# A change to a kernel

A Trainium2 kernel in raw Bass. Each change is traced through the code before it is run; then its result is given, and at the end why.

## The inputs

From the reference program:

~~~python
kernel_name = 'mk_gnn_resnorm_d1_gnn_r32_0fced4'
_drawn_inputs = setup_inputs
def setup_inputs(seed: int=0):
    np.random.seed(seed)
    _w = jnp.asarray
    def _rec_inputs():
        import jax
        import jax.numpy as jnp
        _gk = jax.random.key(seed)
        x = -6.415e-05 + 1 * jax.random.normal(jax.random.fold_in(_gk, 1), (625, 512), jnp.float32)
        _s = jax.random.randint(jax.random.fold_in(_gk, 2), (10000,), 0, 625, jnp.int32)
        _d = jax.random.randint(jax.random.fold_in(_gk, 3), (10000,), 0, 625, jnp.int32)
        _loop = jnp.arange(625, dtype=jnp.int32)
        src = jnp.concatenate([_s, _d, _loop])
        dst = jnp.concatenate([_d, _s, _loop])
        _o = jnp.argsort(dst, stable=True)
        src = src[_o]
        dst = dst[_o]
        edge_type_8 = jax.random.randint(jax.random.fold_in(_gk, 12), (20625,), 0, 8, jnp.int32)
        return (x, src, dst, edge_type_8)
    x, src, dst, edge_type_8 = _rec_inputs()
    def _L0_gnn_setup():
        import jax, jax.numpy as jnp
        import numpy as np
        N = 625
        E = 5000
        D = 512
        R = 8
        key = jax.random.key(seed)
        ks = jax.random.split(key, 8)
        inp = {'input': jax.random.normal(ks[0], (N, D), dtype=jnp.float32), 'heads': jax.random.randint(ks[1], (E,), 0, N), 'tails': jax.random.randint(ks[2], (E,), 0, N), 'rel': jax.random.randint(ks[3], (E,), 0, R), 'W_self': jax.random.normal(ks[4], (D, D), dtype=jnp.float32) * 0.03, 'b_self': jnp.zeros((D,), dtype=jnp.float32), 'W_rel': jax.random.normal(ks[5], (2 * R, D, D), dtype=jnp.float32) * 0.03, 'b_rel': jnp.zeros((2 * R, D), dtype=jnp.float32)}
        return inp
    _L0_gnn_all = _L0_gnn_setup()
    _L0_gnn_in = {k: v for k, v in _L0_gnn_all.items() if k in ('W_self', 'b_self', 'W_rel', 'b_rel')}
    del _L0_gnn_all
    return {'x': x, 'src': src, 'dst': dst, 'edge_type_8': edge_type_8, 'L0_gnn_W_self': _L0_gnn_in['W_self'], 'L0_gnn_b_self': _L0_gnn_in['b_self'], 'L0_gnn_W_rel': _L0_gnn_in['W_rel'], 'L0_gnn_b_rel': _L0_gnn_in['b_rel']}
def setup_inputs(seed=0):
    import zlib
    import numpy as np
    out = dict(_drawn_inputs(seed))
    spreads = {'L0_gnn_b_self': (0.0, 0.379), 'L0_gnn_b_rel': (0.0, 0.1)}
    factors = {}
    for name, (base, spread) in spreads.items():
        noise = np.random.default_rng([zlib.crc32(name.encode()), seed]).standard_normal(out[name].shape)
        drawn = base * np.exp(spread * noise) if base else spread * noise
        out[name] = jnp.asarray(drawn.astype(out[name].dtype))
    for name, factor in factors.items():
        out[name] = (out[name] * factor).astype(out[name].dtype)
    return out
~~~

## The kernel

This version passes the check below. Parts that the changes do not touch are left out, as marked.

~~~python
import concourse.bass as bass
from concourse import mybir
from contextlib import ExitStack
N = 625
D = 512
R = 8
E = 20625
P = 128
NB = (N + P - 1) // P
NP = NB * P
KD = D // P
LASTP = N - (NB - 1) * P
EP = 125
ET = E // EP
CH_T = 11
CHUNKS = 16
CH_E = CH_T * EP
CH_S = CH_E + CH_E % 2
CH_BUF = 8
CH_LAG = 2
SCANS = 4
NO_BUCKET = 200.0
TS = 3
TW = 210
HALVES = CAP_T = 2
CAP = CAP_T * P
BUCKETS = R * NB * TS
COLS = BUCKETS * HALVES
MAX_ROUNDS = (E + CAP - 1) // CAP
SINGLES = 2 * R
SLOTS = 10
G1 = 2
G2 = 4
RB = 3
BPP = 28
BATCHES = (G2 - G1) * BPP
ET_R = BATCHES * RB
RING_B = 7
B_MADE = [3, 3, 3, 3, 3, 3, 3, 3, 4, 0]
B_USED = [0, 3, 3, 3, 3, 3, 3, 3, 3, 4]
assert sum(B_MADE) == sum(B_USED) == BPP and G1 * CH_BUF == CHUNKS and CH_BUF + CH_LAG == 2 * NB
GPR = SINGLES * NB
UPR = R * NB
X_SCALE = 2.0
W_SCALE = 32.0
H_SCALE = X_SCALE * W_SCALE
EPS = 1e-5
P2 = [("a", s) if s < 10 else (("h", (s - 10) // 2) if s % 2 == 0 else ("a", 10 + (s - 11) // 2))
      for s in range(20)]
P1C = [s - 3 if 3 <= s < 18 else None for s in range(20)]
A_STEPS = [(kind, hb) for hb in range(NB) for kind in ("A01", "A2", "T")]
def build(nc, x, xt, src, dst, et, w_self, b_self, w, b, out):
    f32, f16, i32 = mybir.dt.float32, mybir.dt.float16, mybir.dt.int32
    ALU = mybir.AluOpType
    ACT = mybir.ActivationFunctionType
    AX = mybir.AxisListType
    ds = bass.ds
    key_row = nc.dram_tensor("key_row", (CHUNKS, EP, CH_T), f16, kind="Internal").ap()
    ctx = ExitStack()
    with ctx:
        def sb(name, shape, dt):
            return ctx.enter_context(nc.sbuf_tensor(name, shape, dt))
        def sem(name):
            return ctx.enter_context(nc.semaphore(name))
        Hb = sb("Hb", [P, SLOTS, NB, 2, D], f16)
        def slot_f32(s, parts=P):
            return Hb[0:parts, s, :, :, :].rearrange("p m h d -> p (m h d)").bitcast(f32)
        x_stage = slot_f32(6).rearrange("p (k n) -> p k n", k=KD)
        bself = slot_f32(5)[:, 0:D]
        xn = slot_f32(6).rearrange("p (m d) -> p m d", m=NB)
# ... lines 71 to 75 left out
        AB = sb("AB", [P, 2, 2, NB * NP], f16)
        A = [AB[:, p, 0, :].rearrange("p (m n) -> p m n", m=NB) for p in range(2)]
        AT = [AB[:, p, 1, :].rearrange("p (m n) -> p m n", m=NB) for p in range(2)]
        AB_flat = AB[:, :, :, :].rearrange("p a b n -> p (a b n)")
        scan = AB_flat[0:BUCKETS, 0:2 * SCANS * CH_S].bitcast(f32).rearrange("p (c e) -> p c e", c=SCANS)[:, :, 0:CH_E]
        RT_W = 2 * P + COLS
        route = AB_flat[0:EP, 0:RING_B * RB * RT_W].rearrange("p (b t w) -> p b t w", b=RING_B, t=RB)
        XT = sb("XT", [P, KD, 2, NP], f16)
        wf = sb("wf", [P, 2, KD * D], f32)
        whl = sb("whl", [P, 2, 2, KD * D], f16)
        bias = sb("bias", [P, 2, D], f32)
# ... lines 87 to 124 left out
        bank = [ctx.enter_context(nc.psum_tensor(f"bank{i}", [P, 512], f32)) for i in range(8)]
        b_rank, b_total, b_heads, b_tails = bank[6], bank[6][:, ET_R:ET_R + BUCKETS], bank[7], bank[5]
        b_h2, b_a = bank[5], bank[6]
        b_t = bank[7][:, 0:NP // 2].bitcast(f16).rearrange("p (m n) -> p m n", m=NB)
        edges_in = sem("edges_in")
        x_in = [sem(f"x_in{k}") for k in range(KD)]
        bself_in = sem("bself_in")
        w_in = [sem("w_in0"), sem("w_in1")]
        b_in = [sem("b_in0"), sem("b_in1")]
        key_out = sem("key_out")
        key_in = [sem(f"key_in{c}") for c in range(CH_BUF)]
        xn_in = sem("xn_in")
        out_done = sem("out_done")
        const_done = sem("const_done")
        const_step = sem("const_step")
        x_hi = sem("x_hi")
        x_lo = sem("x_lo")
        w_hi = sem("w_hi")
        w_lo = sem("w_lo")
        small = sem("small")
        key_done = sem("key_done")
        h_mm = sem("h_mm")
        h_t = sem("h_t")
        h_hi = sem("h_hi")
        h_lo = sem("h_lo")
        mask_done = sem("mask_done")
        scan_done = sem("scan_done")
        m_done = sem("m_done")
        rank_mm = sem("rank_mm")
        total_done = sem("total_done")
        total_mm = sem("total_mm")
        round_step = sem("round_step")
        rounds_done = sem("rounds_done")
        rounds_read = sem("rounds_read")
        place_step = sem("place_step")
        route_oh = sem("route_oh")
        route_h = sem("route_h")
        route_t = sem("route_t")
        route_mm = sem("route_mm")
        sorted_done = sem("sorted_done")
        a_oh = sem("a_oh")
# ... lines 166 to 179 left out
        def gate(e):
            e.sem_inc(gates, 1)
        def rounds_loop(e):
            reg = e.alloc_register("rounds")
            e.reg_mov(reg, 1)
            return reg
        @block.sync
        def _(sp):
            for k in range(KD):
                sp.dma_start(x_stage[:, k, :], xt[:, k, :]).then_inc(x_in[k], 16)
                sp.dma_start(wf[:, 1, k * D:(k + 1) * D], w_self[:, k * D:(k + 1) * D]).then_inc(x_in[k], 16)
            sp.dma_start(wf[:, 0, :], w[0, :, :]).then_inc(w_in[0], 16)
            sp.dma_start(bself, b_self.to_broadcast([P, D])).then_inc(bself_in, 16)
            reg = rounds_loop(sp)
            def load_w(S, s, slot):
                sp.wait_ge(w_lo, KD * S)
                sp.dma_start(wf[:, slot, :], w[ds(s, 1), :, :].rearrange("a p n -> (a p) n"))\
                    .then_inc(w_in[slot], 16)
            with sp.Fori(0, reg) as rnd:
                with sp.Fori(0, G1) as it:
# ... lines 200 to 214 left out
                load_w(rnd * SINGLES + SINGLES, 0, 0)
                sp.wait_ge(h_mm, rnd * GPR + GPR + NB)
                sp.dma_start(xn[:, 0:NB - 1, :],
                             x[0:(NB - 1) * P, :].rearrange("(m p) d -> p m d", p=P)).then_inc(xn_in, 16)
                sp.dma_start(xn[0:LASTP, NB - 1, :], x[(NB - 1) * P:N, :]).then_inc(xn_in, 16)
                for m in range(NB):
                    sp.wait_ge(o_done, rnd * NB + m + 1)
                    rows = P if m < NB - 1 else LASTP
                    sp.dma_start(out[m * P:m * P + rows, :], o[0:rows, m, :]).then_inc(out_done, 16)
                sp.wait_ge(rounds_done, rnd + 1)
                gate(sp)
                sp.reg_load(reg, rounds_i[0:1, 0:1])
                sp.sem_inc(rounds_read, 1)
                sp.wait_ge(out_done, rnd * (16 * NB) + 16 * NB + 1)
                gate(sp)
        @block.gpsimd
        def _(pool):
            pool.sem_inc(h_lo, 2)
            pool.sem_inc(m_done, SCANS)
            pool.memset(zero_f[:, :], 0.0).then_inc(const_step, 1)
            pool.memset(key[:, CHUNKS - 1, :], NO_BUCKET).then_inc(pads, 1)
            for a in (head1, tail1):
                pool.memset(a[:, ET:ET_R], 0.0).then_inc(pads, 1)
            pool.sem_inc(out_done, 1)
            iota = nc.gpsimd.iota
            iota(iota0[:, :], [[1, 256]], base=0, channel_multiplier=0,
# ... lines 241 to 245 left out
            iota(thresholds[:, :], [[CAP, MAX_ROUNDS]], base=0, channel_multiplier=0,
                 allow_small_or_imprecise_dtypes=True).then_inc(const_done, 1)
            pool.memset(ones[:, :], 1.0).then_inc(const_done, 1)
            pool.memset(zeros[:, :], 0.0).then_inc(const_done, 1)
            pool.memset(offset[:, :], 0.0).then_inc(const_done, 1)
            pool.memset(ident[:, :], 0.0).then_inc(const_step, 1)
            pool.memset(ident_f[:, :], 0.0).then_inc(const_step, 1)
            pool.wait_ge(const_step, 3)
            for m in (ident, ident_f):
                pool.affine_select(out=m[:, :], in_=m[:, :], compare_op=ALU.not_equal, fill=1.0, base=0,
                                   pattern=[[-1, P]], channel_multiplier=1).then_inc(const_done, 1)
            reg = rounds_loop(pool)
            def low(n, slot, gg, m):
                pool.wait_ge(h_hi, n + 1)
                nc.gpsimd.tensor_tensor(Hb[:, ds(slot, 1), m, 1, :].rearrange("p a d -> p (a d)"),
                                        t[:, gg % 2, :],
                                        Hb[:, ds(slot, 1), m, 0, :].rearrange("p a d -> p (a d)"),
                                        ALU.subtract).then_inc(h_lo, 1)
            with pool.Fori(0, reg) as rnd:
                with pool.Fori(0, G1) as it:
                    for gg in range(2 * NB):
                        if gg < CH_BUF:
                            pool.wait_ge(scan_done, rnd * (CHUNKS + 1) + it * CH_BUF + (gg + 2))
                            nc.gpsimd.tensor_tensor(kbuf[:, gg, :], scan[:, gg % SCANS, :], kbuf[:, gg, :],
                                                    ALU.mult).then_inc(m_done, 1)
                        low(rnd * GPR + it * (2 * NB) + gg, it * 2 + gg // NB, gg, gg % NB)
                with pool.Fori(G1, G2) as it:
                    B = 0
                    for gg in range(2 * NB):
                        for _ in range(B_MADE[gg]):
                            pool.wait_ge(route_oh, rnd * BATCHES + it * BPP + (B + 1 - G1 * BPP))
                            j = it * (BPP * RB) + (B * RB - G1 * BPP * RB)
                            nc.gpsimd.tensor_tensor(
                                route[:, B % RING_B, :, P:2 * P], place[:, B % RING_B, :, :],
                                tail1[:, ds(j, RB)].unsqueeze(2).to_broadcast([EP, RB, P]), ALU.mult)\
                                .then_inc(route_t, 1)
                            B += 1
                        low(rnd * GPR + it * (2 * NB) + gg, it * 2 + gg // NB, gg, gg % NB)
                for gg in range(2 * NB):
                    low(rnd * GPR + G2 * 2 * NB + gg, G2 * 2 + gg // NB, gg, gg % NB)
                with pool.Fori(0, R - SLOTS // 2) as g:
                    for gg in range(2 * NB):
                        low(rnd * GPR + g * (2 * NB) + SLOTS * NB + gg, g * 2 + gg // NB, gg, gg % NB)
                pool.wait_ge(rounds_done, rnd + 1)
                gate(pool)
                pool.reg_load(reg, rounds_i[0:1, 0:1])
                pool.sem_inc(rounds_read, 1)
        @block.scalar
        def _(act):
            act.sem_inc(a_ev, 1)
            act.dma_start(si[:, :], src).then_inc(edges_in, 16)
            act.dma_start(di[:, :], dst).then_inc(edges_in, 16)
            act.dma_start(ei[:, :], et).then_inc(edges_in, 16)
            act.dma_start(bias[:, 0, :], b[0:1, :].to_broadcast([P, D])).then_inc(b_in[0], 16)
            act.wait_ge(const_step, 1)
            nc.scalar.activation(sd[:, 0:1], zero_f[:, :], ACT.Sqrt).then_inc(sd_first, 1)
            def split_w(slot, k):
                nc.scalar.activation(whl[:, slot, 0, k * D:(k + 1) * D], wf[:, slot, k * D:(k + 1) * D],
                                     ACT.Copy, scale=W_SCALE).then_inc(w_hi, 1)
            for k in range(KD):
                act.wait_ge(x_in[k], 32)
                nc.scalar.activation(XT[:, k, 0, :], x_stage[:, k, :], ACT.Copy, scale=X_SCALE)\
                    .then_inc(x_hi, 1)
                nc.scalar.activation(whl[:, 1, 0, k * D:(k + 1) * D], wf[:, 1, k * D:(k + 1) * D], ACT.Copy,
                                     scale=W_SCALE).then_inc(x_hi, 1)
                if k == 1:
                    act.wait_ge(key_done, 1)
                    act.dma_start(key_row.rearrange("c p t -> p c t"), key[:, :, :]).then_inc(key_out, 16)
            act.wait_ge(w_in[0], 16)
            for k in range(KD):
                split_w(0, k)
            reg = rounds_loop(act)
            def next_w(S, s, m, slot, k):
                if k == 0:
                    act.wait_ge(w_in[slot], m * 16 + 16)
                    act.wait_ge(h_mm, NB * S)
                split_w(slot, k)
                if k == KD - 1:
                    act.wait_ge(h_t, NB * S)
                    act.dma_start(bias[:, slot, :], b[ds(s, 1), :].to_broadcast([P, D]))\
                        .then_inc(b_in[slot], 16)
            def high(n, slot, gg, m):
                act.wait_ge(h_t, n + NB + 1)
                nc.scalar.activation(Hb[:, ds(slot, 1), m, 0, :].rearrange("p a d -> p (a d)"),
                                     t[:, gg % 2, :], ACT.Copy).then_inc(h_hi, 1)
            def w_turn(rnd, G, gg):
                if gg < KD:
                    next_w(rnd * SINGLES + G * 2 + 1, G * 2 + 1, rnd * R + G, 1, gg)
                if NB <= gg < NB + KD:
                    next_w(rnd * SINGLES + G * 2 + 2, (G * 2 + 2) % SINGLES, rnd * R + G + 1, 0, gg - NB)
            def unit_step(U, kind, hb, par):
                if kind == "A01":
                    act.wait_ge(a_mm, U * 2 + 4)
                    nc.scalar.activation(A[par][:, hb, 0:2 * TW], b_a[:, 0:2 * TW], ACT.Copy)\
                        .then_inc(a_ev, 1)
                if kind == "A2":
                    act.wait_ge(a_mm, U * 2 + 5)
                    nc.scalar.activation(A[par][:, hb, 2 * TW:3 * TW], b_a[:, 0:TW], ACT.Copy)\
                        .then_inc(a_ev, 1)
            with act.Fori(0, reg) as rnd:
                with act.Fori(0, G1) as G:
                    for gg in range(2 * NB):
                        w_turn(rnd, G, gg)
                        high(rnd * GPR + G * (2 * NB) + gg, G * 2 + gg // NB, gg, gg % NB)
                with act.Fori(G1, G2) as G:
                    B = 0
                    for gg in range(2 * NB):
                        w_turn(rnd, G, gg)
                        for _ in range(B_MADE[gg]):
                            act.wait_ge(route_oh, rnd * BATCHES + G * BPP + (B + 1 - G1 * BPP))
                            for i in range(RB):
                                j = G * (BPP * RB) + (B * RB + i - G1 * BPP * RB)
                                last = nc.scalar.activation(
                                    route[:, B % RING_B, i, 0:P], place[:, B % RING_B, i, :], ACT.Copy,
                                    scale=head1[:, ds(j, 1)])
                            last.then_inc(route_h, 1)
                            B += 1
                        high(rnd * GPR + G * (2 * NB) + gg, G * 2 + gg // NB, gg, gg % NB)
                G = G2
                for s in range(20):
                    if s % 2:
                        gg = s // 2
                        w_turn(rnd, G, gg)
                        high(rnd * GPR + G * 2 * NB + gg, G * 2 + gg // NB, gg, gg % NB)
                    if P1C[s] is not None:
                        kind, hb = A_STEPS[P1C[s]]
                        unit_step(rnd * UPR + hb, kind, hb, 0)
                def relation(i, k, par, with_h):
                    for what, j in P2:
                        if what == "a":
                            kind, hb = A_STEPS[j]
                            unit_step(rnd * UPR + (i + 1) * NB + hb, kind, hb, 1 - par)
                        elif with_h:
                            gg = par * NB + j
                            w_turn(rnd, k + SLOTS // 2, gg)
                            high(rnd * GPR + k * (2 * NB) + SLOTS * NB + gg, k * 2 + par, gg, j)
                with act.Fori(0, 3) as k:
                    relation(k * 2, k, 0, True)
                    relation(k * 2 + 1, k, 1, True)
                relation(R - 2, 3, 0, False)
                act.wait_ge(xn_in, rnd * 32 + 32)
                for m in range(NB):
                    rows = P if m < NB - 1 else LASTP
                    nc.scalar.activation(xs[0:rows, m, :], xn[0:rows, m, :], ACT.Copy, scale=H_SCALE)\
                        .then_inc(xs_done, 1)
                for m in range(NB):
                    rows = P if m < NB - 1 else LASTP
                    act.wait_ge(fin_step, rnd * (5 * NB) + m * 5 + 4)
                    nc.scalar.activation(sd[0:rows, m:m + 1], mv[0:rows, m, 1:2], ACT.Sqrt)\
                        .then_inc(sd_done, 1)
                act.wait_ge(b_in[0], rnd * (16 * R) + 16 * R + 16)
                act.wait_ge(rounds_done, rnd + 1)
                gate(act)
# ... lines 399 to 401 left out
        def _(dve):
# ... lines 403 to 407 left out
            def step(ins):
                steps[0] += 1
                ins.then_inc(small, 1)
                dve.wait_ge(small, steps[0])
            def x_part(k):
                dve.wait_ge(x_hi, 2 * k + 2)
                v.scalar_tensor_tensor(XT[:, k, 1, :], x_stage[:, k, :], X_SCALE, XT[:, k, 0, :],
                                       ALU.mult, ALU.subtract)
                v.scalar_tensor_tensor(whl[:, 1, 1, k * D:(k + 1) * D], wf[:, 1, k * D:(k + 1) * D], W_SCALE,
                                       whl[:, 1, 0, k * D:(k + 1) * D], ALU.mult, ALU.subtract)\
                    .then_inc(x_lo, 1)
# ... lines 419 to 434 left out
            step(v.scalar_tensor_tensor(tail1[:, 0:ET], ts_f[:, :], -float(TW), tail1[:, 0:ET], ALU.mult, ALU.add))
            def split_w(n, slot, k):
                dve.wait_ge(w_hi, n * KD + (k + 1))
                v.scalar_tensor_tensor(whl[:, slot, 1, k * D:(k + 1) * D], wf[:, slot, k * D:(k + 1) * D],
                                       W_SCALE, whl[:, slot, 0, k * D:(k + 1) * D],
                                       ALU.mult, ALU.subtract).then_inc(w_lo, 1)
            dve.wait_ge(x_lo, KD)
            dve.sem_inc(w_lo, KD)
            for k in range(KD):
                split_w(0, 0, k)
            dve.wait_ge(bself_in, 16)
            for m in range(NB):
                dve.wait_ge(h_mm, m + 1)
                v.scalar_tensor_tensor(acc[:, m, :], bself, H_SCALE, bank[m][:, :], ALU.mult, ALU.add)\
                    .then_inc(h_t, 1)
            dve.wait_ge(const_done, 9)
            dve.wait_ge(key_done, 1)
            reg = rounds_loop(dve)
            def evacuate(rnd, G, gg, source, shift=0):
                n = rnd * GPR + G * (2 * NB) + (gg + shift)
                if gg % NB == 0:
                    m = rnd * R + G + shift // (2 * NB)
                    dve.wait_ge(b_in[gg // NB], m * 16 + 16)
                dve.wait_ge(h_mm, n + NB + 1)
                dve.wait_ge(h_lo, n + 1)
                v.scalar_tensor_tensor(t[:, gg % 2, :], bias[:, gg // NB % 2, :], H_SCALE, source[:, :],
                                       ALU.mult, ALU.add).then_inc(h_t, 1)
            def w_turn(rnd, G, gg):
                if gg < KD:
                    split_w(rnd * SINGLES + G * 2 + 1, 1, gg)
                if NB <= gg < NB + KD:
                    split_w(rnd * SINGLES + G * 2 + 2, 0, gg - NB)
            def mask_chunk(rnd, it, c):
                dve.wait_ge(key_in[c], rnd * (16 * G1) + it * 16 + 16)
                v.tensor_scalar(kbuf[:, c, :], kbuf[:, c, :], bucket_id[0:BUCKETS, :], None, ALU.is_equal)\
                    .then_inc(mask_done, 1)
            def count_chunk(rnd, it, c):
                C = rnd * CHUNKS + it * CH_BUF + c
                dve.wait_ge(mask_done, C + 1)
                dve.wait_ge(m_done, C + 1)
                dve.wait_ge(scan_done, C + rnd + 1)
                v.tensor_tensor_scan(scan[:, c % SCANS, :], kbuf[:, c, :],
                                     zero_f[0:BUCKETS, :].to_broadcast([BUCKETS, CH_E]),
                                     scan[:, (c - 1) % SCANS, CH_E - 1:CH_E], ALU.add, ALU.add)\
                    .then_inc(scan_done, 1)
            def one_hots(U, u_local, par):
                dve.wait_ge(a_mm, U * 2 + 1)
                T = TS * HALVES
                v.tensor_tensor(ohh[:, par, :, :], iota1[:, 0:P].unsqueeze(1).to_broadcast([P, T, P]),
                                edges[:, 0, ds(u_local * T, T)].unsqueeze(2).to_broadcast([P, T, P]),
                                ALU.is_equal)
                for j in range(T):
                    c = u_local * T + j
                    last = v.tensor_scalar(oht[:, par, j, :], iota1[:, 0:TW], edges[:, 1, ds(c, 1)], None,
                                           ALU.is_equal)
                last.then_inc(a_oh, 1)
            def transposes_out(U, hb, par):
                dve.wait_ge(t_mm, U + 1)
                v.tensor_copy(AT[par][:, :, hb * P:(hb + 1) * P], b_t).then_inc(t_ev, 1)
            with dve.Fori(0, reg) as rnd:
                v.tensor_copy(scan[:, SCANS - 1, CH_E - 1:CH_E], offset[0:BUCKETS, :]).then_inc(scan_done, 1)
                with dve.Fori(0, G1) as it:
                    mask_chunk(rnd, it, 0)
                    count_chunk(rnd, it, 0)
                    for gg in range(2 * NB):
                        evacuate(rnd, it, gg, bank[gg % NB])
                        if gg + 1 < CH_BUF:
                            mask_chunk(rnd, it, gg + 1)
                        w_turn(rnd, it, gg)
                        if gg + 1 < CH_BUF:
                            count_chunk(rnd, it, gg + 1)
                dve.wait_ge(scan_done, rnd * (CHUNKS + 1) + CHUNKS + 1)
                v.tensor_tensor(total[0:BUCKETS, :], scan[:, SCANS - 1, CH_E - 1:CH_E], offset[0:BUCKETS, :],
                                ALU.subtract).then_inc(total_done, 1)
                dve.wait_ge(total_done, rnd + 1)
                v.tensor_scalar(offset[:, :], offset[:, :], -float(CAP), None, ALU.add).then_inc(round_step, 1)
                dve.wait_ge(rank_mm, rnd * CHUNKS + CHUNKS + CH_BUF)
                v.tensor_scalar(half[:, :], b_rank[0:EP, 0:ET_R], float(P + 1), None, ALU.is_ge)\
                    .then_inc(place_step, 1)
                dve.wait_ge(place_step, rnd * 3 + 1)
                v.scalar_tensor_tensor(lo1[:, :], half[:, :], -float(P), b_rank[0:EP, 0:ET_R], ALU.mult, ALU.add)\
                    .then_inc(place_step, 1)
                v.scalar_tensor_tensor(col[:, :], key[:, :, :].rearrange("p c t -> p (c t)")[:, 0:ET_R], float(HALVES),
                                       half[:, :], ALU.mult, ALU.add).then_inc(place_step, 1)
                dve.wait_ge(place_step, rnd * 3 + 3)
                gate(dve)
                with dve.Fori(G1, G2) as it:
                    B = 0
                    for gg in range(2 * NB):
                        for _ in range(B_MADE[gg]):
                            dve.wait_ge(route_mm, rnd * BATCHES + it * BPP + (B + 1 - G1 * BPP))
                            j = it * (BPP * RB) + (B * RB - G1 * BPP * RB)
                            v.tensor_tensor(place[:, B % RING_B, :, :],
                                            iota1[0:EP, 0:P].unsqueeze(1).to_broadcast([EP, RB, P]),
                                            lo1[:, ds(j, RB)].unsqueeze(2).to_broadcast([EP, RB, P]),
                                            ALU.is_equal)
                            for i in range(RB):
                                last = v.tensor_scalar(route[:, B % RING_B, i, 2 * P:RT_W],
                                                       iota0[0:EP, 0:COLS], col[:, ds(j + i, 1)], None,
                                                       ALU.is_equal)
                            last.then_inc(route_oh, 1)
                            B += 1
                        w_turn(rnd, it, gg)
                        evacuate(rnd, it, gg, bank[gg % NB])
                dve.wait_ge(route_mm, rnd * BATCHES + BATCHES + RING_B)
                for p in range(2):
# ... lines 541 to 544 left out
                G = G2
                U = rnd * UPR
# ... lines 547 to 550 left out
                dve.wait_ge(round_step, rnd * 4 + 2)
                v.tensor_scalar(over[:, :], thresholds[:, :], most[0:1, 0:1], None, ALU.is_lt)\
                    .then_inc(round_step, 1)
                dve.wait_ge(round_step, rnd * 4 + 3)
# ... lines 555 to 569 left out
                def relation(i, k, par, with_h):
# ... lines 571 to 574 left out
                    for what, j in P2:
# ... lines 576 to 581 left out
                        elif with_h:
                            gg = par * NB + j
                            evacuate(rnd, k, gg, b_h2, SLOTS * NB)
                            w_turn(rnd, k + SLOTS // 2, gg)
                with dve.Fori(0, 3) as k:
                    relation(k * 2, k, 0, True)
                    relation(k * 2 + 1, k, 1, True)
                relation(R - 2, 3, 0, False)
                def messages(m):
                    dve.wait_ge(out_mm, rnd * NB + m + 1)
                    v.tensor_tensor(acc[:, m, :], acc[:, m, :], bank[m][:, :], ALU.add).then_inc(acc_ev, 1)
                def fin(m, n):
                    dve.wait_ge(fin_step, rnd * (5 * NB) + m * 5 + n)
                def statistics(m):
                    rows = P if m < NB - 1 else LASTP
                    dve.wait_ge(xs_done, rnd * NB + m + 1)
                    dve.wait_ge(acc_ev, rnd * NB + m + 2)
# ... lines 599 to 605 left out
                    fin(m, 3)
                    v.tensor_scalar(mv[0:rows, m, 1:2], mv[0:rows, m, 1:2], EPS * H_SCALE ** 2, None, ALU.add)\
                        .then_inc(fin_step, 1)
                def normalise(m):
                    rows = P if m < NB - 1 else LASTP
                    dve.wait_ge(sd_first, 1)
                    dve.wait_ge(sd_done, rnd * NB + m + 1)
                    v.reciprocal(rstd[0:rows, m:m + 1], sd[0:rows, m:m + 1]).then_inc(fin_step, 1)
                    fin(m, 5)
                    v.tensor_scalar(o[0:rows, m, :], y[0:rows, m, :], mv[0:rows, m, 0:1],
                                    rstd[0:rows, m:m + 1], ALU.subtract, ALU.mult).then_inc(o_done, 1)
                for m in range(NB):
                    messages(m)
                    if m:
                        statistics(m - 1)
                        normalise(m - 1)
                statistics(NB - 1)
                normalise(NB - 1)
                dve.reg_load(reg, rounds_i[0:1, 0:1])
                dve.wait_ge(o_done, rnd * NB + NB)
                dve.wait_ge(round_step, rnd * 4 + 4)
        @block.tensor
        def _(pe):
            pe.sem_inc(rank_mm, CH_BUF)
            pe.sem_inc(route_mm, RING_B)
            pe.sem_inc(a_mm, 3)
            def h_products(dest, m, wslot, part=None):
                mm = []
                for k in range(KD):
                    for xh, wh in ((0, 0), (0, 1), (1, 0)):
                        mm.append((k, xh, wh))
                todo = mm if part is None else mm[part * 6:part * 6 + 6]
                for k, xh, wh in todo:
                    last = nc.tensor.matmul(dest[:, :], XT[:, k, xh, m * P:(m + 1) * P],
                                            whl[:, wslot, wh, k * D:(k + 1) * D],
                                            start=(k, xh, wh) == mm[0], stop=(k, xh, wh) == mm[-1])
                if part != 0:
                    last.then_inc(h_mm, 1)
            for k in range(KD):
                pe.wait_ge(x_lo, k + 1)
                for m in range(NB):
                    for xh, wh in ((0, 0), (0, 1), (1, 0)):
                        last = nc.tensor.matmul(bank[m][:, :], XT[:, k, xh, m * P:(m + 1) * P],
                                                whl[:, 1, wh, k * D:(k + 1) * D],
                                                start=(k, xh, wh) == (0, 0, 0), stop=(k, xh, wh) == (KD - 1, 1, 0))
                    if k == KD - 1:
                        last.then_inc(h_mm, 1)
            pe.wait_ge(const_done, 9)
            reg = rounds_loop(pe)
            def group(n, S, gg, part=None):
                if part != 1:
                    if gg % NB == 0:
                        pe.wait_ge(w_lo, S * KD + 2 * KD)
                    pe.wait_ge(h_t, n + 1)
                h_products(bank[gg % NB], gg % NB, gg // NB, part)
            def unit_step(U, kind, hb, par, up):
                if kind == "A01":
                    pe.wait_ge(a_oh, U + 1)
                    pe.wait_ge(a_ev, U * 2 + 1)
                    for j in range(2 * HALVES):
                        ts = j // HALVES
                        last = nc.tensor.matmul(b_a[:, ts * TW:(ts + 1) * TW], ohh[:, up, j, :], oht[:, up, j, :],
                                                start=j % HALVES == 0, stop=j % HALVES == HALVES - 1)
                    last.then_inc(a_mm, 1)
                if kind == "A2":
                    pe.wait_ge(a_ev, U * 2 + 2)
                    for j in range(2 * HALVES, 3 * HALVES):
                        last = nc.tensor.matmul(b_a[:, 0:TW], ohh[:, up, j, :], oht[:, up, j, :],
                                                start=j % HALVES == 0, stop=j % HALVES == HALVES - 1)
                    last.then_inc(a_mm, 1)
                if kind == "T":
                    pe.wait_ge(a_ev, U * 2 + 3)
                    pe.wait_ge(t_ev, U + 1)
                    for tb in range(NB):
                        last = nc.tensor.transpose(b_t[:, tb, :], A[par][:, hb, tb * P:(tb + 1) * P], ident[:, :])
                    last.then_inc(t_mm, 1)
            with pe.Fori(0, reg) as rnd:
                pe.wait_ge(acc_ev, rnd * NB + 1)
                gate(pe)
                with pe.Fori(0, G1) as it:
                    for gg in range(2 * NB):
                        group(rnd * GPR + it * (2 * NB) + gg, rnd * SINGLES + it * 2 + gg // NB, gg)
                        c = gg - CH_LAG
                        if c < 0:
                            continue
                        pe.wait_ge(m_done, rnd * CHUNKS + it * CH_BUF + (c + 1 + SCANS))
                        tiles = kbuf[:, c, :].rearrange("b (p t) -> b t p", t=CH_T)
                        for i in range(CH_T):
                            last = nc.tensor.matmul(b_rank[0:EP, ds(it * (CH_BUF * CH_T) + c * CH_T + i, 1)],
                                                    tiles[:, i, :], ones[0:BUCKETS, 0:1],
                                                    start=True, stop=True)
                        last.then_inc(rank_mm, 1)
                for dest in (b_heads, b_tails):
                    nc.tensor.matmul(dest[:, 0:COLS], zeros[:, :], whl[:, 0, 0, 0:COLS], start=True, stop=False,
                                     skip_group_check=True)
                with pe.Fori(G1, G2) as it:
                    B = 0
                    for gg in range(2 * NB):
                        group(rnd * GPR + it * (2 * NB) + gg, rnd * SINGLES + it * 2 + gg // NB, gg)
                        for _ in range(B_USED[gg]):
                            n = rnd * BATCHES + it * BPP + (B + 1 - G1 * BPP)
                            pe.wait_ge(route_h, n)
                            pe.wait_ge(route_t, n)
                            for i in range(RB):
                                o_h = route[:, B % RING_B, i, :]
                                nc.tensor.matmul(b_heads[:, 0:COLS], o_h[:, 0:P], o_h[:, 2 * P:RT_W],
                                                 start=False, stop=False, skip_group_check=True)
                                last = nc.tensor.matmul(b_tails[:, 0:COLS], o_h[:, P:2 * P], o_h[:, 2 * P:RT_W],
                                                        start=False, stop=False, skip_group_check=True)
                            last.then_inc(route_mm, 1)
                            B += 1
# ... lines 717 to 720 left out
                G = G2
                for s in range(20):
                    if s == min(s for s in range(20) if P1C[s] is not None):
                        pe.wait_ge(round_step, rnd * 4 + 2)
                    gg = s // 2
                    group(rnd * GPR + G * 2 * NB + gg, rnd * SINGLES + G * 2 + gg // NB, gg, s % 2)
                    if P1C[s] is not None:
                        kind, hb = A_STEPS[P1C[s]]
                        unit_step(rnd * UPR + hb, kind, hb, 0, hb % 2)
                pe.wait_ge(h_t, rnd * GPR + SLOTS * NB + NB)
                for m in range(NB):
                    nc.tensor.matmul(bank[m][:, :], zeros[:, :], whl[:, 0, 0, 0:D], start=True, stop=False,
                                     skip_group_check=True)
                def relation(i, k, slot, par, build_next, with_h):
                    up = (1 + par) % 2
                    pe.wait_ge(t_ev, rnd * UPR + (i + 1) * NB + 1)
                    pe.wait_ge(h_lo, rnd * GPR + (i * 2 + 1) * NB + 2)
                    for s, (what, j) in enumerate(P2):
                        if s == 10:
                            pe.wait_ge(h_lo, rnd * GPR + (i * 2 + 2) * NB + 2)
                        d, nb = s // 10, s % 10 // 2
                        lhs = (AT, A)[d][par]
# ... lines 743 to 754 left out
                        if what == "h" and with_h:
                            if j == 0:
                                pe.wait_ge(w_lo, rnd * (SINGLES * KD) + k * (2 * KD) + (SLOTS + par + 2) * KD)
                            pe.wait_ge(h_t, rnd * GPR + k * (2 * NB) + (SLOTS * NB + par * NB + j + NB))
                            h_products(b_h2, j, par)
                with pe.Fori(0, 3) as k:
# ... lines 761 to 768 left out
def kernel(**inputs):
# ... lines 770 to 773 left out
    def tiles(a):
        return np.ascontiguousarray(np.asarray(a).reshape(EP, ET))
    def weights(a):
        a = np.asarray(a)
        a = np.swapaxes(a, -1, -2).reshape(*a.shape[:-2], KD, P, D)
        return np.ascontiguousarray(np.swapaxes(a, -2, -3).reshape(*a.shape[:-3], P, KD * D))
# ... lines 780 to 796 left out
    args = [nc.dram_tensor(k, v.shape, mybir.dt.from_np(v.dtype), kind="ExternalInput").ap()
            for k, v in arrays.items()]
    out = nc.dram_tensor("out_dram", (N, D), mybir.dt.float32, kind="ExternalOutput").ap()
# ... lines 800 to 803 left out
~~~

## The check

Each version is built for the chip and then run in the instruction-level simulator with its race detector on. The run must end, and the outputs must be finite and agree with the reference within bounds. A version can fail by a data race, a semaphore race, a deadlock, NaN or inf, wrong values, a read of memory that it has not written, or a refusal by the build. The simulator fills memory that was never written with NaN and refuses most reads of bytes that still belong to an earlier tile. The race detector takes semaphore waits and drains, with what follows from them, as order. Queue order serves between TensorE's matmuls and transposes, except in the row-tile case below; on another engine it does not order a compute instruction's write after an earlier compute instruction's read, whatever the distance. It also counts as data races, when nothing orders them, two engines on one PSUM bank and 32-partition quadrant, reads included; two matmuls from different row tiles of one tiling mode into one bank and quadrant; and two Pool instructions in which different Q7 cores both read or both write the same 16 partitions, the cores being counted from each operand's start partition. A wait on an engine's compute instruction covers its earlier compute instructions. Most reads of SBUF or PSUM bytes last written under another tensor's name are refused, padding included.

## Change 1, to the kernel above

~~~diff
--- before.py
+++ after.py
@@ -19,6 +19,8 @@
 CH_BUF = 8
 CH_LAG = 2
 SCANS = 4
+SEED_LEAD = 3
+SEEDS = 2 * NB - SEED_LEAD
 NO_BUCKET = 200.0
 TS = 3
 TW = 210
@@ -144,6 +146,7 @@
         small = sem("small")
         key_done = sem("key_done")
         h_mm = sem("h_mm")
+        h_seed = sem("h_seed")
         h_t = sem("h_t")
         h_hi = sem("h_hi")
         h_lo = sem("h_lo")
@@ -268,7 +271,10 @@
                             pool.wait_ge(scan_done, rnd * (CHUNKS + 1) + it * CH_BUF + (gg + 2))
                             nc.gpsimd.tensor_tensor(kbuf[:, gg, :], scan[:, gg % SCANS, :], kbuf[:, gg, :],
                                                     ALU.mult).then_inc(m_done, 1)
-                        low(rnd * GPR + it * (2 * NB) + gg, it * 2 + gg // NB, gg, gg % NB)
+                        if gg < SEED_LEAD:
+                            low(rnd * GPR + it * (2 * NB) + gg, it * 2 + gg // NB, gg, gg % NB)
+                    pool.wait_ge(h_t, rnd * GPR + it * (2 * NB) + 3 * NB)
+                    pool.sem_inc(h_lo, SEEDS)
                 with pool.Fori(G1, G2) as it:
                     B = 0
                     for gg in range(2 * NB):
@@ -315,12 +321,12 @@
             for k in range(KD):
                 split_w(0, k)
             reg = rounds_loop(act)
-            def next_w(S, s, m, slot, k):
+            def next_w(S, s, m, slot, k, bias_k=KD - 1):
                 if k == 0:
                     act.wait_ge(w_in[slot], m * 16 + 16)
                     act.wait_ge(h_mm, NB * S)
                 split_w(slot, k)
-                if k == KD - 1:
+                if k == bias_k:
                     act.wait_ge(h_t, NB * S)
                     act.dma_start(bias[:, slot, :], b[ds(s, 1), :].to_broadcast([P, D]))\
                         .then_inc(b_in[slot], 16)
@@ -328,9 +334,9 @@
                 act.wait_ge(h_t, n + NB + 1)
                 nc.scalar.activation(Hb[:, ds(slot, 1), m, 0, :].rearrange("p a d -> p (a d)"),
                                      t[:, gg % 2, :], ACT.Copy).then_inc(h_hi, 1)
-            def w_turn(rnd, G, gg):
+            def w_turn(rnd, G, gg, bias_k=KD - 1):
                 if gg < KD:
-                    next_w(rnd * SINGLES + G * 2 + 1, G * 2 + 1, rnd * R + G, 1, gg)
+                    next_w(rnd * SINGLES + G * 2 + 1, G * 2 + 1, rnd * R + G, 1, gg, bias_k)
                 if NB <= gg < NB + KD:
                     next_w(rnd * SINGLES + G * 2 + 2, (G * 2 + 2) % SINGLES, rnd * R + G + 1, 0, gg - NB)
             def unit_step(U, kind, hb, par):
@@ -345,8 +351,22 @@
             with act.Fori(0, reg) as rnd:
                 with act.Fori(0, G1) as G:
                     for gg in range(2 * NB):
-                        w_turn(rnd, G, gg)
-                        high(rnd * GPR + G * (2 * NB) + gg, G * 2 + gg // NB, gg, gg % NB)
+                        n = rnd * GPR + G * (2 * NB) + gg
+                        w_turn(rnd, G, gg, 0)
+                        if gg < SEEDS:
+                            to = gg + SEED_LEAD
+                            if to % NB == 0 or gg == 0:
+                                act.wait_ge(b_in[to // NB], (rnd * R + G) * 16 + 16)
+                            act.wait_ge(h_t, n + (SEED_LEAD + 1))
+                            nc.scalar.activation(bank[to % NB][:, :], bias[:, to // NB, :], ACT.Copy,
+                                                 scale=H_SCALE).then_inc(h_seed, 1)
+                        if gg < SEED_LEAD:
+                            high(n, G * 2 + gg // NB, gg, gg % NB)
+                        else:
+                            act.wait_ge(h_mm, n + (NB + 1))
+                            nc.scalar.activation(
+                                Hb[:, ds(G * 2 + gg // NB, 1), gg % NB, 0, :].rearrange("p a d -> p (a d)"),
+                                bank[gg % NB][:, :], ACT.Copy).then_inc(h_hi, 1)
                 with act.Fori(G1, G2) as G:
                     B = 0
                     for gg in range(2 * NB):
@@ -497,12 +517,21 @@
                     mask_chunk(rnd, it, 0)
                     count_chunk(rnd, it, 0)
                     for gg in range(2 * NB):
-                        evacuate(rnd, it, gg, bank[gg % NB])
+                        if gg < SEED_LEAD:
+                            evacuate(rnd, it, gg, bank[gg % NB])
                         if gg + 1 < CH_BUF:
                             mask_chunk(rnd, it, gg + 1)
                         w_turn(rnd, it, gg)
                         if gg + 1 < CH_BUF:
                             count_chunk(rnd, it, gg + 1)
+                        if gg >= SEED_LEAD:
+                            n = rnd * GPR + it * (2 * NB) + gg
+                            dve.wait_ge(h_hi, n + 1)
+                            v.tensor_tensor(
+                                Hb[:, ds(it * 2 + gg // NB, 1), gg % NB, 1, :].rearrange("p a d -> p (a d)"),
+                                bank[gg % NB][:, :],
+                                Hb[:, ds(it * 2 + gg // NB, 1), gg % NB, 0, :].rearrange("p a d -> p (a d)"),
+                                ALU.subtract).then_inc(h_t, 1)
                 dve.wait_ge(scan_done, rnd * (CHUNKS + 1) + CHUNKS + 1)
                 v.tensor_tensor(total[0:BUCKETS, :], scan[:, SCANS - 1, CH_E - 1:CH_E], offset[0:BUCKETS, :],
                                 ALU.subtract).then_inc(total_done, 1)
@@ -629,7 +658,7 @@
             pe.sem_inc(rank_mm, CH_BUF)
             pe.sem_inc(route_mm, RING_B)
             pe.sem_inc(a_mm, 3)
-            def h_products(dest, m, wslot, part=None):
+            def h_products(dest, m, wslot, part=None, seeded=False):
                 mm = []
                 for k in range(KD):
                     for xh, wh in ((0, 0), (0, 1), (1, 0)):
@@ -638,7 +667,8 @@
                 for k, xh, wh in todo:
                     last = nc.tensor.matmul(dest[:, :], XT[:, k, xh, m * P:(m + 1) * P],
                                             whl[:, wslot, wh, k * D:(k + 1) * D],
-                                            start=(k, xh, wh) == mm[0], stop=(k, xh, wh) == mm[-1])
+                                            start=(k, xh, wh) == mm[0] and not seeded,
+                                            stop=(k, xh, wh) == mm[-1], skip_group_check=seeded)
                 if part != 0:
                     last.then_inc(h_mm, 1)
             for k in range(KD):
@@ -652,12 +682,15 @@
                         last.then_inc(h_mm, 1)
             pe.wait_ge(const_done, 9)
             reg = rounds_loop(pe)
-            def group(n, S, gg, part=None):
+            def group(n, S, gg, part=None, seed=None):
                 if part != 1:
                     if gg % NB == 0:
                         pe.wait_ge(w_lo, S * KD + 2 * KD)
-                    pe.wait_ge(h_t, n + 1)
-                h_products(bank[gg % NB], gg % NB, gg // NB, part)
+                    if seed is None:
+                        pe.wait_ge(h_t, n + 1)
+                    else:
+                        pe.wait_ge(h_seed, seed)
+                h_products(bank[gg % NB], gg % NB, gg // NB, part, seed is not None)
             def unit_step(U, kind, hb, par, up):
                 if kind == "A01":
                     pe.wait_ge(a_oh, U + 1)
@@ -684,7 +717,9 @@
                 gate(pe)
                 with pe.Fori(0, G1) as it:
                     for gg in range(2 * NB):
-                        group(rnd * GPR + it * (2 * NB) + gg, rnd * SINGLES + it * 2 + gg // NB, gg)
+                        group(rnd * GPR + it * (2 * NB) + gg, rnd * SINGLES + it * 2 + gg // NB, gg,
+                              seed=None if gg < SEED_LEAD
+                              else rnd * (G1 * SEEDS) + it * SEEDS + (gg - SEED_LEAD + 1))
                         c = gg - CH_LAG
                         if c < 0:
                             continue
~~~

### Trace

1. The hunks, in order.
 - Constants `SEED_LEAD = 3` and `SEEDS = 7`.
 - New semaphore `h_seed`.
 - Pool, first G1 loop: `low` runs only for gg 0..2, followed by a wait on `h_t` and `sem_inc(h_lo, 7)`.
 - ScalarE `next_w`/`w_turn`: `bias_k` moves the slot-1 bias DMA to k = 0 in this loop.
 - ScalarE loop: writes `bias * 64` into `bank[to % NB]`, and for gg >= 3 casts the bank straight into Hb hi.
 - VectorE loop: for gg >= 3 no `evacuate`; it writes Hb lo from bank minus hi and increments `h_t`.
 - TensorE: seeded groups have no `start` and wait on `h_seed`.

2. Operands. The seed is an fp32 `[128,512]` write of one whole bank (2 KiB) by ScalarE, a legal 4-byte write. The new subtract has one PSUM input and one SBUF input, with an fp16 SBUF output. Pool touches no PSUM. `t` is bypassed for gg >= 3, and the hi and lo writers cover the same slots 0..3 as before. These operands are legal.

3. Does a matmul without `start` add onto the seed? The Trainium skill's PSUM page says ScalarE writes leave `has_written` alone, that a matmul adds where the bit is set, and that a nonzero seed is unsafe where a bit is clear. The bits must therefore be set in every seeded bank.
 - Startup products write `bank[m][:, :]` for m = 0..4, all 512 columns and 128 partitions. The start matmul clears the bits and sets them again at once.
 - The first seeded groups (gg 3 and 4) use banks 3 and 4, with bits set by the startup products. gg 5..7 use banks 0..2, written by gg 0..2. gg 8 and 9 use banks 3 and 4 again.
 - Rank matmuls use bank 6 only. A later round starts after `zeros` and message matmuls on banks 0..4, full width.
 No path leaves a bit clear, so the sum is 64*bias + product, as before up to rounding order.

4. Does the seed overwrite a bank still in use? Group n' is finished when `h_t >= n'+6` (5 startup increments, then one per group). The seed at gg waits `h_t >= n+4`, which is group n-2 = to-5, the bank's last user.
 - it=0, gg=0: bank 3, `h_t >= 4`, startup m=3 evacuated.
 - gg=6: bank 4, `h_t >= 10`, group 4 done.
 - it=1, gg=0: bank 3, `h_t >= 14`, group 8 done.
 VectorE's increment for a seeded group follows `h_hi`, so ScalarE's read is also over.

5. Reads of the bank. ScalarE waits `h_mm >= n+6`: startup 5 plus groups 0..n, exact. VectorE waits `h_hi >= n+1`, after ScalarE's read completes, so the two reads never overlap. Unseeded TensorE group n=10 waits `h_t >= 11`, which is group 5 in bank 0. Phase-two group 20 waits 21, which is group 15. PSUM collisions are ordered away.

6. `h_seed` counts. TensorE gg=3 waits 1, gg=9 waits 7, and it=1 gg=3 waits 8. ScalarE increments at gg=0..6, once each, giving 1..7 and then 8..14. The values match.

7. Bias contents. Seed gg=0 waits `b_in[0] >= G*16+16`: the startup load for G=0, and for G=1 the load issued at G=0 gg=8 (value 32). gg=2 has to=5 and waits `b_in[1] >= 16`; that load is issued at gg=0 thanks to `bias_k=0`.
 Is a bias row overwritten early? The G=1 slot-1 DMA waits `h_t >= 15`, i.e. group 9, whose matmuls waited on seed 7, so all slot-1 seed reads are complete. The slot-0 DMA at gg=8 waits `h_t >= 10`, i.e. group 4, covering VectorE's reads for 0..2 and the seeds for 3 and 4. Each earlier DMA count was awaited before the next DMA was issued, so completions do not mix.

8. Can Pool's plain `sem_inc(h_lo, 7)` pass `low` at gg=2, still in flight? A sequencer increment is not a completion signal by itself. Its wait is `h_t >= it*10+15`, VectorE's gg=9. Before that, VectorE's `count_chunk(7)` waits `m_done >= 8`, i.e. 4 preset plus mults 0..3. Mult 3 is a Pool instruction issued after `low` of gg=2, and a wait on it covers the earlier one. For it=1, `m_done >= 16` requires mult 11, again after that `low`. The increment is ordered after every low, so the suspicion falls.

9. `h_lo` values: 2, then 3, 4, 5, then 12; in it=1 13, 14, 15, then 22. `evacuate` n=2 needs 3 (low 0, same half of `t`). n=10 needs 11, met only by 12. n=12 needs 13, low 10. n=20 needs 21, met by 22. Relation i=0 waits 7, reached only at 12, after Pool has seen `h_t` 15, so VectorE's direct lo writes are covered. i=1 waits 17, reached at 22. Phase two continues from 22 with one per group, as the old count did.

10. Deadlock trace.
 - TensorE groups 0..2 need `h_t` 1..3 and the weights. ScalarE gg=0 needs `h_t` 4, 5, `w_in[1]` 16 and the bias, then seeds bank 3 and waits for evacuate 0, which VectorE performs before its `w_turn`.
 - ScalarE gg=2 seeds group 5; VectorE's evacuate 2 needs only group 2. Pool low 2 follows, then mult 3.
 - VectorE gg=3 splits w before waiting for `h_hi` 4. That needs group 3, seed 1 and rank chunk 0, whose mult came before low 0.
 - Group 5 needs `w_lo` 12, done by VectorE gg=3 before that wait.
 - ScalarE gg=5 waits `h_mm >= 10`, group 4, seeded at gg=1. VectorE gg=5 then gets `w_hi`.
 - VectorE gg=6 needs mult 3, already free of seeded groups. gg=9 needs group 9, seeded at gg=6.
 - ScalarE G=1, gg=0 waits `h_t` 15, which VectorE gg=9 gives without ScalarE's help. Pool then adds 7, and evacuate 10 proceeds.
 No cycle appears.

11. Hb reuse. Slots 0..3 do not touch bself (slot 5) or x_stage (slot 6). In a later round ScalarE's hi write follows `h_mm` of the new group, after TensorE's old relation reads, and VectorE's lo write follows `h_hi`. The aliases in lines 71 to 75 are left out, and the relation's lines partly so. The printed waits give VectorE the same ordering chain that Pool had.

12. Forecast. The riskiest new access is the nonzero ScalarE seed under matmuls without `start`. It is closed by the full-width writes that set every bit in banks 0..4 and by the `h_t >= n+4` wait. The next riskiest is the lump `h_lo` increment, closed by `count_chunk`'s wait on `m_done`. No fault was found, so a pass is expected.

Verdict before the run: it passes the check (chance of passing: 86 in 100).

### Result

The version passed the check.

## Why change 1 passed

A near version deadlocked:

~~~text
DeadlockException: Deadlock detected!
simulate(): machine quiescent with 6 timeline(s) still parked — deadlock:
  Core 0: ACT waits for an instruction of its own.
  The program has branches, so an instruction said to be still to come may never run.
  Core 0: ACT is stuck at I-1209 (EventSemaphore, just before kernel.py:361): b_in1 (Sem109) is 0 and must be >= 16. ACT I-1229 (DMACopy, kernel.py:331) would add 16, but comes 7 instructions after this wait, on the same engine; 3 more instructions would add to it.
[cut]
~~~

From that version to this one:

~~~diff
--- before.py
+++ after.py
@@ -322,10 +322,10 @@
                 split_w(0, k)
             reg = rounds_loop(act)
-            def next_w(S, s, m, slot, k):
+            def next_w(S, s, m, slot, k, bias_k=KD - 1):
                 if k == 0:
                     act.wait_ge(w_in[slot], m * 16 + 16)
                     act.wait_ge(h_mm, NB * S)
                 split_w(slot, k)
-                if k == KD - 1:
+                if k == bias_k:
                     act.wait_ge(h_t, NB * S)
                     act.dma_start(bias[:, slot, :], b[ds(s, 1), :].to_broadcast([P, D]))\
@@ -335,7 +335,7 @@
                 nc.scalar.activation(Hb[:, ds(slot, 1), m, 0, :].rearrange("p a d -> p (a d)"),
                                      t[:, gg % 2, :], ACT.Copy).then_inc(h_hi, 1)
-            def w_turn(rnd, G, gg):
+            def w_turn(rnd, G, gg, bias_k=KD - 1):
                 if gg < KD:
-                    next_w(rnd * SINGLES + G * 2 + 1, G * 2 + 1, rnd * R + G, 1, gg)
+                    next_w(rnd * SINGLES + G * 2 + 1, G * 2 + 1, rnd * R + G, 1, gg, bias_k)
                 if NB <= gg < NB + KD:
                     next_w(rnd * SINGLES + G * 2 + 2, (G * 2 + 2) % SINGLES, rnd * R + G + 1, 0, gg - NB)
@@ -353,5 +353,5 @@
                     for gg in range(2 * NB):
                         n = rnd * GPR + G * (2 * NB) + gg
-                        w_turn(rnd, G, gg)
+                        w_turn(rnd, G, gg, 0)
                         if gg < SEEDS:
                             to = gg + SEED_LEAD
~~~

The easiest break was ScalarE waiting for its own later DMA. At gg = 2, `to` is 5, so it runs `act.wait_ge(b_in[to // NB], (rnd * R + G) * 16 + 16)`, which in the first trip is `b_in[1]` >= 16. Only ScalarE loads that bias, inside `next_w`.

With `k == KD - 1` the first slot-1 load comes at gg = 3, behind the wait on the same in-order queue. The message says exactly this: `b_in1` is 0 and must be >= 16, and I-1229, 7 instructions after the wait, would add 16. No schedule escapes it.

Here `w_turn(rnd, G, gg, 0)` gives `if k == bias_k:` at gg = 0, before the first seed. The DMA's guard `h_t >= NB * S` is met: 5 at G = 0 comes from startup, and 15 at G = 1 from group 9, which also ends every earlier slot-1 seed read. In the kernel before the change only VectorE needed slot 1, at gg = 5, so issue at gg = 3 was enough.

The rule, that a wait cannot be met by a later instruction of the same queue, is in the message. The nonzero seed holds because the full-width startup products leave the bits of banks 0 to 4 set (PSUM page); the chip itself was not run.

The trace in hindsight. The forecast was right. Step 7 decided it: the slot-1 load "is issued at gg=0 thanks to `bias_k=0`", the difference from the deadlocked version. Step 3 closed the other main risk.

Step 10 has two false phrases. Evacuate 2 does not need "only group 2": it also waits `h_lo` >= 3, Pool's low 0, which needs ScalarE's `high` at gg = 0; both precede it, so nothing is stuck. The other is that `h_t` 15 comes "without ScalarE's help". VectorE's gg = 9 waits `h_hi` >= 10, which ScalarE supplies with its gg = 9 cast in G = 0. That cast precedes the G = 1 wait in the queue, so there is still no cycle.

Step 11 leans on left-out alias and relation lines, and step 10 on unprinted weight loads. The pass settles these doubts for the simulator only, on this input.

To carry over. When a change makes an engine consume a buffer that the same engine loads by DMA, compare the trip of the first wait with the trip that issues the load: the issue must come first in that queue, and its own guard must be reachable by then.
